# A change to a kernel

A Trainium2 kernel in Tile for eight cores. Each change is traced through the code before it is run; then its result is given, and at the end why.

## The inputs

From the reference program:

~~~python
kernel_name = 'mk_macaron_d1_jaxref_r4_7e7b45'
_drawn_inputs = setup_float32
def setup_float32(seed: int=0):
    np.random.seed(seed)
    _w = jnp.asarray
    def _L0_attn_setup():
        import jax, jax.numpy as jnp
        import numpy as np
        DT = 0.01
        DAMP_MIN = 0.0005
        BATCH, SEQ, D_IN, N_STATE = (16, 512, 256, 128)
        key = jax.random.key(0)
        k1, k2, k3, k4, k5 = jax.random.split(key, 5)
        u = jax.random.normal(k1, (BATCH, SEQ, D_IN), jnp.float32)
        A_real = jnp.minimum(jax.random.normal(k2, (N_STATE,), jnp.float32) * 0.1 - DAMP_MIN, -DAMP_MIN)
        A_imag = jax.random.normal(k3, (N_STATE,), jnp.float32)
        B = jax.random.normal(k4, (N_STATE, D_IN), jnp.float32) * 0.02
        C = jax.random.normal(k5, (D_IN, N_STATE), jnp.float32) * 0.02
        return {'u': u, 'A_real': A_real, 'A_imag': A_imag, 'B': B, 'C': C}
    _L0_attn_in = _L0_attn_setup()
    def _L0_ffn_setup():
        import jax, jax.numpy as jnp
        import numpy as np
        B, S, D, E, F = (2, 512, 256, 8, 1024)
        key = jax.random.key(0)
        ks = jax.random.split(key, 4)
        return {'hidden_states': jax.random.normal(ks[0], (B, S, D), dtype=jnp.float32), 'Wr': jax.random.normal(ks[1], (D, E), dtype=jnp.float32) * (1.0 / np.sqrt(D)), 'W1': jax.random.normal(ks[2], (E, D, F), dtype=jnp.float32) * (1.0 / np.sqrt(D)), 'b1': jnp.zeros((E, F), dtype=jnp.float32), 'W2': jax.random.normal(ks[3], (E, F, D), dtype=jnp.float32) * (1.0 / np.sqrt(F)), 'b2': jnp.zeros((E, D), dtype=jnp.float32)}
    _L0_ffn_in = _L0_ffn_setup()
    _d = {'L0_attn_u': _L0_attn_in['u'], 'L0_attn_A_real': _L0_attn_in['A_real'], 'L0_attn_A_imag': _L0_attn_in['A_imag'], 'L0_attn_B': _L0_attn_in['B'], 'L0_attn_C': _L0_attn_in['C'], 'L0_ffn_Wr': _L0_ffn_in['Wr'], 'L0_ffn_W1': _L0_ffn_in['W1'], 'L0_ffn_b1': _L0_ffn_in['b1'], 'L0_ffn_W2': _L0_ffn_in['W2'], 'L0_ffn_b2': _L0_ffn_in['b2']}
    _x0 = _d['L0_attn_u']
    _d['L0_attn_u'] = jax.random.normal(jax.random.fold_in(jax.random.key(0), 1), (1, 4096, 256), dtype=_x0.dtype)
    del _x0
    return _d
def setup_float32(seed=0):
    import zlib
    import numpy as np
    out = dict(_drawn_inputs(seed))
    spreads = {'L0_ffn_b1': (0.0, 0.279), 'L0_ffn_b2': (0.0, 0.1)}
    factors = {}
    for name, (base, spread) in spreads.items():
        noise = np.random.default_rng([zlib.crc32(name.encode()), seed]).standard_normal(out[name].shape)
        drawn = base * np.exp(spread * noise) if base else spread * noise
        out[name] = jnp.asarray(drawn.astype(out[name].dtype))
    for name, factor in factors.items():
        out[name] = (out[name] * factor).astype(out[name].dtype)
    return out
def setup_inputs():
    return {k: jnp.asarray(v).astype(jnp.bfloat16) for k, v in setup_float32(0).items()}
~~~

## The kernel

This version passes the check below. Parts that the changes do not touch are left out, as marked.

~~~python
import math
from concourse import mybir
import concourse.bass as bass
from concourse.libnrt import PhysicalAddress, get_dma_mask_from_physical, logical_to_physical_core_id
F32 = mybir.dt.float32
BF16 = mybir.dt.bfloat16
F16 = mybir.dt.float16
ALU = mybir.AluOpType
ACTF = mybir.ActivationFunctionType
AX = mybir.AxisListType
E = 8
CAP = 64
def input_shard_spec():
    return {"L0_attn_u": (None, ("core_a", "core_b", "hbm"), None)}
class K:
    def __init__(self, tc, ins, outs, const, work, psum):
        self.tc, self.nc, self.ins, self.outs = tc, tc.nc, ins, outs
        self.c, self.w, self.ps = const, work, psum
    def bank(self, name, shape=None, dtype=F32, tag="h"):
        shape = shape or [128, 512]
        return self.ps.tile(shape, dtype, name=name, tag=tag)
    def loads(self):
        nc, c, ins = self.nc, self.c, self.ins
        self.x = c.tile([128, 4, 256], BF16, name="x")
        xin = ins["L0_attn_u"][0].rearrange("(p j) d -> p j d", j=4)
        for h in range(2):
            nc.sync.dma_start(out=self.x[:, 2 * h:2 * h + 2], in_=xin[:, 2 * h:2 * h + 2])
        self.wr = c.tile([128, 2, 8], BF16, name="wr")
        nc.scalar.dma_start(out=self.wr[:], in_=ins["L0_ffn_Wr"].rearrange("(k p) e -> p k e", p=128))
        self.bmat = c.tile([128, 256], BF16, name="bmat")
        self.cmat = c.tile([128, 2, 128], BF16, name="cmat")
        self.b1r = c.tile([64, 128], BF16, name="b1r")
        self.ari = c.tile([128, 2], BF16, name="ari")
        self.w1 = c.tile([128, 8, 2, 1024], BF16, name="w1")
        self.w2 = c.tile([128, 8, 8, 256], BF16, name="w2")
        self.b2 = c.tile([8, 256], BF16, name="b2")
        w1 = lambda e: nc.sync.dma_start(out=self.w1[:, e], in_=ins["L0_ffn_W1"][e].rearrange("(k p) f -> p k f", p=128))
        w1(0)
        for e in range(E):
            if e < E - 1:
                w1(e + 1)
            nc.sync.dma_start(out=self.w2[:, e], in_=ins["L0_ffn_W2"][e].rearrange("(k p) d -> p k d", p=128))
            if e == 0:
                nc.sync.dma_start(out=self.ari[:, 0:1], in_=ins["L0_attn_A_real"].rearrange("(n o) -> n o", o=1))
                nc.sync.dma_start(out=self.ari[:, 1:2], in_=ins["L0_attn_A_imag"].rearrange("(n o) -> n o", o=1))
                nc.sync.dma_start(out=self.b1r[:], in_=ins["L0_ffn_b1"].rearrange("e (k p) -> (e k) p", p=128))
            if e == 3:
                nc.sync.dma_start(out=self.b2[:], in_=ins["L0_ffn_b2"][:, :])
                nc.sync.dma_start(out=self.bmat[:], in_=ins["L0_attn_B"][:, :])
                nc.sync.dma_start(out=self.cmat[:], in_=ins["L0_attn_C"].rearrange("(k p) n -> p k n", p=128))
    def consts(self):
        nc, c = self.nc, self.c
        warm = c.tile([128, 1], F32, name="warm")
        nc.vector.memset(warm[:], 0.0)
        nc.scalar.activation(out=warm[:], in_=warm[:], func=ACTF.Gelu)
        self.ident = c.tile([128, 128], BF16, name="ident")
        nc.gpsimd.memset(self.ident[:], 1.0)
        nc.gpsimd.affine_select(out=self.ident[:], in_=self.ident[:], compare_op=ALU.is_equal, fill=0.0,
                                base=0, pattern=[[-1, 128]], channel_multiplier=1)
        self.ltri = c.tile([128, 128], BF16, name="ltri")
        nc.gpsimd.memset(self.ltri[:], 1.0)
        nc.gpsimd.affine_select(out=self.ltri[:], in_=self.ltri[:], compare_op=ALU.is_gt, fill=0.0,
                                base=0, pattern=[[1, 128]], channel_multiplier=-1)
        self.ones = c.tile([128, 128], BF16, name="ones")
        nc.vector.memset(self.ones[:], 1.0)
        self.idle = c.tile([128, 512], BF16, name="idle")
        nc.vector.memset(self.idle[:], 0.0)
        self.ones16 = c.tile([128, 64], F16, name="ones16")
        nc.vector.memset(self.ones16[:], 1.0)
        self.iota = c.tile([128, 512], F16, name="iota")
        nc.gpsimd.iota(self.iota[:], pattern=[[256, 8], [1, 64]], base=0, channel_multiplier=0,
                       allow_small_or_imprecise_dtypes=True)
        self.e256 = c.tile([1, 4, 8], BF16, name="e256")
        nc.gpsimd.iota(self.e256[:], pattern=[[0, 4], [256, 8]], base=0, channel_multiplier=0,
                       allow_small_or_imprecise_dtypes=True)
        self.rev = c.tile([128, 8], F32, name="rev")
        nc.gpsimd.iota(self.rev[:], pattern=[[-1, 8]], base=8, channel_multiplier=0,
                       allow_small_or_imprecise_dtypes=True)
        self.full = c.tile([128, 8], F32, name="full")
        nc.gpsimd.iota(self.full[:], pattern=[[256, 8]], base=CAP, channel_multiplier=0,
                       allow_small_or_imprecise_dtypes=True)
        self.ends = c.tile([1, 2, 8], F32, name="ends")
        nc.gpsimd.iota(self.ends[:, 0], pattern=[[1, 8]], base=1, channel_multiplier=0,
                       allow_small_or_imprecise_dtypes=True)
        nc.gpsimd.iota(self.ends[:, 1], pattern=[[-1, 8]], base=8, channel_multiplier=0,
                       allow_small_or_imprecise_dtypes=True)
        self.ptsc = c.tile([128, 8], F32, name="ptsc")
        for s in range(2):
            nc.gpsimd.iota(self.ptsc[64 * s:64 * s + 64, :], pattern=[[256, 8]], base=0, channel_multiplier=1,
                           allow_small_or_imprecise_dtypes=True)
        self.mhalf = c.tile([128, 4], F32, name="mhalf")
        nc.gpsimd.memset(self.mhalf[:], -0.5)
    def warm(self, n):
        for _ in range(n):
            t = self.bank("idle_out")
            self.nc.tensor.matmul(t[:], lhsT=self.ones[:], rhs=self.idle[:], start=True, stop=True)
    def consts2(self):
        nc, c = self.nc, self.c
        bps = self.bank("bps", [128, 64], BF16)
        nc.tensor.transpose(bps[:], self.b1r[:], self.ident[0:64, 0:64])
        self.b1 = c.tile([128, 8, 8], F32, name="b1")
        nc.vector.tensor_copy(out=self.b1[:].rearrange("p e k -> p (e k)"), in_=bps[:])
    def consts3(self):
        nc, c = self.nc, self.c
        self.bt = c.tile([128, 2, 128], BF16, name="bt")
        self.ct = c.tile([128, 266], BF16, name="ct")
        tp = self.bank("tpb", [128, 2, 2, 128], BF16, tag="m")
        for k in range(2):
            nc.tensor.transpose(tp[:, 0, k], self.bmat[:, k * 128:(k + 1) * 128], self.ident[:])
            nc.tensor.transpose(tp[:, 1, k], self.cmat[:, k, :], self.ident[:])
        nc.scalar.copy(out=self.bt[:], in_=tp[:, 0])
        nc.scalar.copy(out=self.ct[:, 0:256].rearrange("p (k d) -> p k d", k=2), in_=tp[:, 1])
    def consts4(self):
        nc = self.nc
        cw = self.bank("cw", [128, 10], tag="m")
        for i in range(4):
            nc.tensor.matmul(cw[:], lhsT=self.cmat[:, i % 2, :], rhs=self.wrh[:, i // 2, i % 2, :], start=(i == 0), stop=(i == 3))
        nc.scalar.copy(out=self.ct[:, 256:266], in_=cw[:])
    def tables(self):
        nc, c = self.nc, self.c
        g = nc.gpsimd
        TT = lambda o, a, b, op: g.tensor_tensor(out=o, in0=a, in1=b, op=op)
        t = lambda n, *w: c.tile([128, *(w or (1,))], F32, name=n)
# ... lines 124 to 138 left out
    def tables_a(self):
        nc, c = self.nc, self.c
        g = nc.gpsimd
        TT = lambda o, a, b, op: g.tensor_tensor(out=o, in0=a, in1=b, op=op)
        t = lambda n, *w: c.tile([128, *(w or (1,))], F32, name=n)
# ... lines 144 to 163 left out
    def cmul(self, eng, out, x, p, L, s=""):
        t = lambda n, *w: self.c.tile([128, *w], F32, name=n + s, tag=n + s)
        s1, s2 = t("s1", 2, 256), t("s2", 2, 256)
        eng.tensor_tensor(out=s1[:, :, 0:L], in0=x, in1=p[:, 0:1].to_broadcast([128, 2, L]), op=ALU.mult)
        eng.tensor_tensor(out=s2[:, :, 0:L], in0=x[:, ::-1], in1=p[:, 1:2].to_broadcast([128, 2, L]), op=ALU.mult)
        eng.tensor_tensor(out=out[:, 0], in0=s1[:, 0, 0:L], in1=s2[:, 0, 0:L], op=ALU.subtract)
        eng.tensor_tensor(out=out[:, 1], in0=s1[:, 1, 0:L], in1=s2[:, 1, 0:L], op=ALU.add)
    def tables_b(self):
        nc, c = self.nc, self.c
        g = nc.gpsimd
        TT = lambda o, a, b, op: g.tensor_tensor(out=o, in0=a, in1=b, op=op)
        t = lambda n, *w: c.tile([128, *(w or (1,))], F32, name=n)
# ... lines 176 to 182 left out
        L = 1
# ... lines 184 to 188 left out
    def tables_v(self):
        nc, u, rt = self.nc, self.u, self.rt
        lo, hi = slice(1, 257), slice(257, 513)
        m = self.c.tile([128, 2, 256], F32, name="um")
        pr, pi = u[:, 0, 256:257], u[:, 1, 256:257]
        nc.scalar.activation(out=m[:, 0], in_=u[:, 1, lo], func=ACTF.Copy, scale=pi)
        nc.scalar.activation(out=m[:, 1], in_=u[:, 1, lo], func=ACTF.Copy, scale=pr)
        nc.scalar.activation(out=rt[:, hi], in_=rt[:, lo], func=ACTF.Copy, scale=rt[:, 256:257])
        self.um = m
    def tables_v2(self):
        nc, u, m = self.nc, self.u, self.um
        lo, hi = slice(1, 257), slice(257, 513)
        pr, pi = u[:, 0, 256:257], u[:, 1, 256:257]
        nc.vector.scalar_tensor_tensor(out=u[:, 0, hi], in0=u[:, 0, lo], scalar=pr, in1=m[:, 0], op0=ALU.mult, op1=ALU.subtract)
        nc.vector.scalar_tensor_tensor(out=u[:, 1, hi], in0=u[:, 0, lo], scalar=pi, in1=m[:, 1], op0=ALU.mult, op1=ALU.add)
    def tables_c(self):
        u, rt, c = self.u, self.rt, self.c
        TT = lambda o, a, b, op: self.nc.gpsimd.tensor_tensor(out=o, in0=a, in1=b, op=op)
        rev = lambda ap: ap[:, ::-1].rearrange("n (p j) -> n j p", j=4)
        self.atv = c.tile([128, 2, 4, 128], BF16, name="atv")
        for i in range(2):
            TT(self.atv[:, i], rev(u[:, i, 0:512]), rev(rt[:, 0:512]), ALU.mult)
    def tables_d(self):
        nc, c = self.nc, self.c
        g = nc.gpsimd
        TT = lambda o, a, b, op: g.tensor_tensor(out=o, in0=a, in1=b, op=op)
        t = lambda n, *w: c.tile([128, *(w or (1,))], F32, name=n)
# ... lines 216 to 228 left out
    def tables_e(self):
        nc, c = self.nc, self.c
        g = nc.gpsimd
        cr = self.cr
        t = lambda n, *w: c.tile([128, *(w or (1,))], F32, name=n)
# ... lines 234 to 241 left out
    def tables_late(self):
        nc, c = self.nc, self.c
        self.ub = c.tile([128, 2, 512], F16, name="ub")
        self.ubt = c.tile([128, 2, 512], F32, name="ubt")
        ui = self.u[:, 1, 0:512]
        nc.scalar.activation(out=self.ubt[:, 0], in_=ui, func=ACTF.Copy, scale=self.nbi[:])
        nc.scalar.activation(out=self.ubt[:, 1], in_=ui, func=ACTF.Copy, scale=self.be[:, 0:1])
    def tables_ub(self):
        for i in range(2):
            self.nc.vector.scalar_tensor_tensor(out=self.ub[:, i], in0=self.u[:, 0, 0:512], scalar=self.be[:, i:i + 1], in1=self.ubt[:, i],
                                                op0=ALU.mult, op1=ALU.add)
    def tables_kt(self):
        nc = self.nc
        self.kt = self.c.tile([128, 2, 4, 128], BF16, name="kt")
        tp = self.bank("tpk", [128, 2, 4, 128], BF16, tag="m")
        for i in range(2):
            for j in range(4):
                nc.tensor.transpose(tp[:, i, j], self.atv[:, i, j], self.ident[:])
        nc.scalar.copy(out=self.kt[:], in_=tp[:])
    def rstd_of(self, var, s, n):
        g = self.nc.gpsimd
        rstd = self.w.tile([128, n], F32, name=f"rstd{s}")
        ve = self.w.tile([128, n], F32, name=f"ve{s}")
        g.tensor_scalar(out=ve[:], in0=var, scalar1=1e-5, scalar2=0.0, op0=ALU.add, op1=ALU.add)
        g.tensor_tensor(out=rstd[:], in0=ve[:], in1=self.mhalf[:, 0:n], op=ALU.pow)
        return rstd
    def xj(self, j):
        return self.acc[j // 2][:, j % 2]
    def add_x(self):
        nc = self.nc
        self.acc = [self.bank(f"acc{h}", [128, 2, 256], tag=f"acc{h}") for h in range(2)]
        for j in range(4):
            nc.tensor.matmul(self.xj(j), lhsT=self.ident[:], rhs=self.x[:, j], start=(j % 2 == 0), stop=False, skip_group_check=True)
    def first_logits(self):
        nc, c, V = self.nc, self.c, self.nc.vector
        xt = self.w.tile([128, 2, 2, 2, 128], BF16, name="xtr1")
        sps = self.bank("sps", [128, 8], tag="m")
        for h in range(2):
            tp = self.bank(f"txr1{h}", [128, 2, 2, 128], BF16)
            if h == 0:
                for k in range(2):
                    nc.tensor.matmul(sps[:], lhsT=self.ones[:], rhs=self.wr[:, k, :], start=(k == 0), stop=(k == 1))
            for k in range(2):
                for j in range(2):
                    nc.tensor.transpose(tp[:, k, j], self.x[:, 2 * h + j, k * 128:(k + 1) * 128], self.ident[:])
            nc.scalar.copy(out=xt[:, h], in_=tp[:])
        st = self.w.tile([128, 2, 6], F32, name="str")
        var = self.var1 = self.w.tile([128, 4, 2], F32, name="var1")
        ssum = c.tile([128, 8], F32, name="ssum")
        wrc = c.tile([128, 2, 10], F32, name="wrc")
        self.wrh = c.tile([128, 2, 2, 10], BF16, name="wrh")
        V.memset(wrc[:, :, 8], -1.0 / 256)
        V.memset(wrc[:, :, 9], -1.0 / 4096)
        V.tensor_scalar(out=ssum[:], in0=sps[:], scalar1=-1.0 / 256, scalar2=None, op0=ALU.mult)
        V.bn_stats(out=st[:, 0], in_=self.x[:, 0])
        V.tensor_tensor(out=wrc[:, :, 0:8], in0=self.wr[:], in1=ssum[:].unsqueeze(1).to_broadcast([128, 2, 8]), op=ALU.add)
        V.bn_stats(out=st[:, 1], in_=self.x[:, 1])
        V.tensor_copy(out=self.wrh[:, 0], in_=wrc[:])
        V.bn_aggr(out=var[:, 0], in_=st[:, 0])
        V.tensor_tensor(out=self.wrh[:, 1], in0=wrc[:], in1=self.wrh[:, 0], op=ALU.subtract)
        V.bn_aggr(out=var[:, 1], in_=st[:, 1])
        self.ident16 = c.tile([128, 128], F16, name="ident16")
        V.tensor_copy(out=self.ident16[:], in_=self.ident[:])
        lps = self.bank("lps1", [128, 4, 10], tag="m")
        for j in range(4):
            for i in range(4):
                nc.tensor.matmul(lps[:, j], lhsT=xt[:, j // 2, i % 2, j % 2], rhs=self.wrh[:, i // 2, i % 2, :], start=(i == 0), stop=(i == 3))
        return lps
    def ffn(self, lps, s, hook, mid):
        nc, w = self.nc, self.w
        V = nc.vector
        b3 = lambda ap: ap.unsqueeze(2).to_broadcast([128, 4, 8])
        be_ = lambda ap: ap.unsqueeze(1).to_broadcast([128, 4, 8])
        t8 = lambda n, dt=F32: w.tile([128, 4, 8], dt, name=f"{n}{s}")
        t4 = lambda n: w.tile([128, 4], F32, name=f"{n}{s}")
        src = self.xj if s == 2 else (lambda j: self.x[:, j])
        nm = w.tile([128, 4, 2], F32, name=f"nm{s}")
        var = self.var1 if s == 1 else w.tile([128, 4, 2], F32, name=f"var{s}")
# ... lines 320 to 325 left out
        else:
            lgs = t8("lgs")
            lg = lgs[:]
            V.tensor_tensor(out=lg, in0=lps[:, :, 0:8], in1=self.lx[:], op=ALU.add)
            V.tensor_tensor(out=nm[:], in0=lps[:, :, 8:10], in1=self.lxm[:], op=ALU.add)
        mx = t4("mx")
        V.tensor_reduce(out=mx[:], in_=lg, axis=AX.X, op=ALU.max)
        d, oh = t8("d"), t8("oh", BF16)
        V.tensor_tensor(out=d[:], in0=lg, in1=b3(mx[:]), op=ALU.subtract)
        key, km = t8("key"), t4("km")
        V.scalar_tensor_tensor(out=key[:], in0=d[:], scalar=0.0, in1=be_(self.rev[:]), op0=ALU.is_ge, op1=ALU.mult)
        V.tensor_reduce(out=km[:], in_=key[:], axis=AX.X, op=ALU.max)
        V.tensor_tensor(out=oh[:], in0=key[:], in1=b3(km[:]), op=ALU.is_equal)
        pps = self.bank(f"pps{s}", [128, 4, 8], tag="y")
        ohv = oh[:].rearrange("p (s j) e -> p s j e", j=2)
        pv = pps[:].rearrange("p (s j) e -> p s j e", j=2)
        nc.tensor.matmul(pps[:], lhsT=self.ones[0:1, :], rhs=self.e256[:], start=True, stop=False, skip_group_check=True)
        self.warm(1 if s == 1 else 2)
        nc.tensor.matmul(pps[:], lhsT=self.ltri[:], rhs=oh[:], start=False, stop=False, skip_group_check=True)
        nc.tensor.matmul(pv[:, :, 1, :], lhsT=self.ones[:], rhs=ohv[:, :, 0, :], start=False, stop=True, skip_group_check=True)
        self.warm(2 if s == 1 else 4)
        pe, col = t8("pe"), t4("col")
        if s == 2:
            st = w.tile([128, 2, 6], F32, name=f"stf{s}")
            for j in range(2):
                V.bn_stats(out=st[:, j], in_=src(j))
            for j in range(2):
                V.bn_aggr(out=var[:, j], in_=st[:, j])
        V.tensor_tensor(out=pe[:], in0=pps[:], in1=oh[:], op=ALU.mult)
        V.tensor_reduce(out=col[:], in_=pe[:], axis=AX.X, op=ALU.add)
        junk = w.tile([128, 256], BF16, name=f"junk{s}")
# ... lines 357 to 363 left out
        xc = w.tile([128, 4, 256], BF16, name=f"xc{s}")
        for j in [2 * h + i for h in hs for i in range(2)]:
            nc.scalar.activation(out=xc[:, j], in_=src(j), func=ACTF.Identity, bias=nm[:, j, 0:1])
        P = w.tile([128, 4, 512], F16, name=f"P{s}", tag="P")
        xg = w.tile([128, 2, 8, 2, 64], BF16, name=f"xg{s}", tag="xg")
        gps = {}
        for h in hs:
            for j in (2 * h, 2 * h + 1):
                V.tensor_scalar(out=P[:, j], in0=self.iota[:], scalar1=col[:, j:j + 1], scalar2=rstd[h][:, j % 2:j % 2 + 1], op0=ALU.is_equal, op1=ALU.mult)
            gp = [self.bank(f"gps{s}{h}{q}", [128, 2, 256]) for q in range(2)]
            gps[h] = gp
            for q in range(2):
                for i in range(2):
                    k, c = (q, i) if h == hs[0] else (i, q)
                    for j in range(2):
                        nc.tensor.matmul(gp[q][:, i], lhsT=xc[:, 2 * h + j, k * 128:(k + 1) * 128], rhs=P[:, 2 * h + j, 256 * c:256 * c + 256],
                                         start=(j == 0), stop=(j == 1))
        th, num, dn, p05 = t8("th"), t8("num"), t8("dn"), t4("p05")
        for h in range(2):
            V.tensor_tensor(out=th[:, 2 * h:2 * h + 2], in0=d[:, 2 * h:2 * h + 2], in1=rstd[h][:].unsqueeze(2).to_broadcast([128, 2, 8]), op=ALU.mult)
        split = lambda ap: ap.rearrange("p k (e r) -> p k e r", r=64)
        a, b = hs
        V.tensor_copy(out=xg[:, 0, :, a, :], in_=gps[a][0][:].rearrange("p k (e r) -> p (k e) r", r=64))
        nc.scalar.copy(out=xg[:, 1, :, a, :], in_=gps[a][1][:].rearrange("p k (e r) -> p (k e) r", r=64))
        nc.scalar.copy(out=xg[:, :, 0:4, b, :], in_=split(gps[b][0][:]))
        V.tensor_copy(out=xg[:, :, 4:8, b, :], in_=split(gps[b][1][:]))
        if s == 1:
            self.consts2()
        PT = w.tile([128, 8, 256], BF16, name=f"PT{s}", tag="PT")
        oht = w.tile([8, 4, 128], BF16, name=f"oht{s}")
        ctb = w.tile([128, 2, 256], F16, name=f"ctb{s}")
        nc.scalar.activation(out=th[:], in_=th[:], func=ACTF.Tanh, scale=0.5)
        ctp = self.bank(f"ctp{s}", [128, 2, 2, 128], tag="m")
        dgs = [[w.tile([128, 128], F16, name=f"dg{s}{i}{j}") for j in range(4)] for i in range(2)]
        ohp = t8("ohp", BF16)
        def weights0(j):
            nc.scalar.activation(out=dgs[0][j][:], in_=self.ident16[:], func=ACTF.Copy, scale=col[:, j:j + 1])
        def weights1():
            V.tensor_scalar(out=num[:], in0=th[:], scalar1=1.0, scalar2=None, op0=ALU.add)
            V.tensor_scalar(out=dn[:], in0=th[:], scalar1=-1.0, scalar2=1.0, op0=ALU.mult, op1=ALU.add)
            V.reciprocal(out=dn[:], in_=dn[:])
            V.tensor_tensor(out=num[:], in0=num[:], in1=dn[:], op=ALU.mult)
        def weights2():
            V.tensor_reduce(out=p05[:], in_=num[:], axis=AX.X, op=ALU.add)
            V.tensor_scalar(out=p05[:], in0=p05[:], scalar1=2.0, scalar2=None, op0=ALU.mult)
            V.reciprocal(out=p05[:], in_=p05[:])
            V.tensor_tensor(out=ohp[:], in0=oh[:], in1=b3(p05[:]), op=ALU.mult)
        def weights2b():
            for j in range(4):
                V.tensor_scalar(out=dgs[1][j][:], in0=self.ident16[:], scalar1=p05[:, j:j + 1], scalar2=None, op0=ALU.mult)
        def weights3():
            for i in range(2):
                for j in range(4):
                    h = j // 2
                    nc.tensor.matmul(ctp[64 * h:64 * h + 64, i, j % 2], lhsT=self.ones16[:], rhs=dgs[i][j][:], start=True, stop=True)
            nc.scalar.copy(out=ctb[:].rearrange("p i t -> p (i t)"), in_=ctp[:].rearrange("p i j t -> p (i j t)"))
        def weights4():
            otp = self.bank(f"otp{s}", [8, 4, 128], BF16, tag="m")
            for j in range(4):
                nc.tensor.transpose(otp[:, j], ohp[:, j], self.ident[:])
            nc.scalar.copy(out=oht[:], in_=otp[:])
        ysb = w.tile([128, 8, 256], BF16, name=f"ysb{s}", tag="ysb")
        hts = {}
        def slots(e):
            V.scalar_tensor_tensor(out=PT[:, e], in0=ctb[:, 0], scalar=self.ptsc[:, e:e + 1], in1=ctb[:, 1], op0=ALU.is_equal, op1=ALU.mult)
        def up(e):
            hb = w.tile([128, 8, 128], BF16, name=f"hb{s}{e}", tag="hb")
            ht = w.tile([128, 8, 128], BF16, name=f"ht{s}{e}", tag="ht")
            hts[e] = ht
            for q in range(2):
                hp = self.bank(f"hp{s}{e}{q}", [128, 4, 128])
                for f in range(4):
                    for k in range(2):
                        ff = 4 * q + f
                        nc.tensor.matmul(hp[:, f], lhsT=self.w1[:, e, k, ff * 128:(ff + 1) * 128],
# ... lines 439 to 441 left out
                nc.scalar.activation(out=ht[:, 4 * q:4 * q + 4], in_=hb[:, 4 * q:4 * q + 4], func=ACTF.Gelu)
        def down(e):
            ht = hts.pop(e)
            yp = self.bank(f"yp{s}{e}", [128, 256], tag="y")
            for f in range(8):
                nc.tensor.matmul(yp[:], lhsT=ht[:, f], rhs=self.w2[:, e, f], start=(f == 0), stop=(f == 7))
            nc.scalar.copy(out=ysb[:, e], in_=yp[:])
        def back(e, hs):
            for j in range(2):
                for h in hs:
                    nc.tensor.matmul(self.acc[h][:, j], lhsT=PT[64 * h:64 * h + 64, e, j * 128:(j + 1) * 128],
                                     rhs=ysb[64 * h:64 * h + 64, e], start=False, stop=(e == 7), skip_group_check=True)
        cnt = w.tile([1, 2, 2, 8], F32, name=f"cnt{s}")
        flag = w.tile([1, 2, 2], mybir.dt.int32, name=f"flag{s}")
        def spilled():
            fps = self.bank(f"fps{s}", [1, 32], tag="m")
            nc.tensor.matmul(fps[:], lhsT=self.ones[:, 0:1], rhs=oh[:].rearrange("p j e -> p (j e)"), start=True, stop=True)
            nc.scalar.copy(out=cnt[:].rearrange("o h j e -> o (h j e)"), in_=fps[:])
        def spilled2():
            top = w.tile([1, 8], F32, name=f"top{s}")
            last = w.tile([1, 2, 2, 8], F32, name=f"last{s}")
            V.tensor_tensor(out=cnt[:, :, 0], in0=cnt[:, :, 0], in1=cnt[:, :, 1], op=ALU.add)
            V.tensor_tensor(out=top[:], in0=cnt[:, 0, 0], in1=cnt[:, 1, 0], op=ALU.max)
            for i in range(2):
                V.scalar_tensor_tensor(out=last[:, i], in0=top[:].unsqueeze(1).to_broadcast([1, 2, 8]), scalar=float(CAP * (i + 1)), in1=self.ends[:],
                                       op0=ALU.is_gt, op1=ALU.mult)
            V.tensor_reduce(out=flag[:], in_=last[:], axis=AX.X, op=ALU.max)
        early = {6: (0,), 7: (1, 2)} if s == 1 else {}
        for e in range(E):
            up(e)
            for q in early.get(e, ()):
                back(q, (0, 1))
            if e >= 1:
                down(e - 1)
            if e == 1:
                weights1()
# ... lines 478 to 480 left out
                weights0(2 * e - 1)
            if e == 2:
                weights2()
            if e == 3:
                weights2b()
                spilled2()
            if e == 4:
                weights3()
            if e == 6:
                weights4()
            for q in {5: (0, 1, 2), 6: (3,), 7: (4, 5, 6, 7)}.get(e, ()):
                slots(q)
            hook(e)
        for e in range(sum(map(len, early.values())), 6):
            back(e, (0, 1))
        self.spill(s, flag, pe, col, p05, xc, rstd)
        for j in range(4):
            nc.tensor.matmul(self.xj(j), lhsT=oht[:, j], rhs=self.b2[:], start=False, stop=False, skip_group_check=True)
        down(7)
        back(6, (0, 1))
        for h in range(2):
            back(7, (h,))
        hook(8)
    def spill(self, s, flag, pe, col, p05, xc, rstd):
        nc, w, tc = self.nc, self.w, self.tc
        n = nc.values_load(flag[:, 0, 0:1], min_val=0, max_val=8)
        with tc.If(n > 0, preferred_fallthrough_block=False):
            first = 8 - nc.values_load(flag[:, 0, 1:2], min_val=1, max_val=8)
            n2 = nc.values_load(flag[:, 1, 0:1], min_val=0, max_val=8)
            self.spill_slots(s, first, n, col, p05, xc, rstd)
            with tc.If(n2 > 0, preferred_fallthrough_block=False):
                first = 8 - nc.values_load(flag[:, 1, 1:2], min_val=1, max_val=8)
                self.spill_all(s, first, n2, pe, p05, xc, rstd)
    def spill_slots(self, s, first, n, col, p05, xc, rstd):
        nc, w, tc, V = self.nc, self.w, self.tc, self.nc.vector
        with tc.For_i(first, n) as e:
            one = bass.ds(e, 1)
            cm = w.tile([128, 4], F32, name=f"spc{s}", tag="spc")
            V.tensor_tensor(out=cm[:], in0=col[:], in1=self.full[:, one].to_broadcast([128, 4]), op=ALU.subtract)
            P = w.tile([128, 2, 4, 64], F16, name=f"spP{s}", tag="spP")
            for j in range(4):
                V.tensor_scalar(out=P[:, 0, j], in0=self.iota[:, 0:64], scalar1=cm[:, j:j + 1], scalar2=rstd[j // 2][:, j % 2:j % 2 + 1],
                                op0=ALU.is_equal, op1=ALU.mult)
            gp = self.bank(f"spg{s}", [128, 2, 2, 64])
            for k in range(2):
                for j in range(4):
                    nc.tensor.matmul(gp[:, k, j // 2], lhsT=xc[:, j, k * 128:(k + 1) * 128], rhs=P[:, 0, j], start=(j % 2 == 0), stop=(j % 2 == 1))
            xg = w.tile([128, 2, 128], BF16, name=f"spg{s}", tag="spg")
            nc.scalar.copy(out=xg[:], in_=gp[:].rearrange("p k h r -> p k (h r)"))
            for j in range(4):
                V.tensor_scalar(out=P[:, 1, j], in0=self.iota[:, 0:64], scalar1=cm[:, j:j + 1], scalar2=p05[:, j:j + 1],
                                op0=ALU.is_equal, op1=ALU.mult)
            hb = w.tile([128, 8, 128], BF16, name=f"sphb{s}", tag="sphb")
            ht = w.tile([128, 8, 128], BF16, name=f"spht{s}", tag="spht")
            for q in range(2):
                hp = self.bank(f"spu{s}{q}", [128, 4, 128])
                for f in range(4 * q, 4 * q + 4):
                    for k in range(2):
# ... lines 539 to 542 left out
                nc.scalar.activation(out=ht[:, 4 * q:4 * q + 4], in_=hb[:, 4 * q:4 * q + 4], func=ACTF.Gelu)
            tp = self.bank(f"spt{s}", [128, 2, 128])
            for j in range(4):
                h = j // 2
                nc.tensor.matmul(tp[64 * h:64 * h + 64, j % 2], lhsT=P[:, 1, j], rhs=self.ident16[:], start=True, stop=True)
            PT = w.tile([128, 2, 128], BF16, name=f"spPT{s}", tag="spPT")
            V.tensor_copy(out=PT[:], in_=tp[:])
            yp = self.bank(f"spy{s}", [128, 256])
            for f in range(8):
                nc.tensor.matmul(yp[:], lhsT=ht[:, f], rhs=self.w2[:, one, f].rearrange("p o d -> p (o d)"), start=(f == 0), stop=(f == 7))
            yo = w.tile([128, 256], BF16, name=f"spo{s}", tag="spo")
            V.tensor_copy(out=yo[:], in_=yp[:])
            for j in range(2):
                for h in range(2):
                    nc.tensor.matmul(self.acc[h][:, j], lhsT=PT[64 * h:64 * h + 64, j], rhs=yo[64 * h:64 * h + 64],
                                     start=False, stop=False, skip_group_check=True)
    def spill_all(self, s, first, n, pe, p05, xc, rstd):
        nc, w, tc = self.nc, self.w, self.tc
        over = w.tile([128, 4, 8], F32, name=f"spv{s}", tag="spv")
        lim = w.tile([128, 8], F32, name=f"spl{s}", tag="spl")
        nc.vector.tensor_scalar(out=lim[:], in0=self.full[:], scalar1=float(CAP), scalar2=None, op0=ALU.add)
        nc.vector.tensor_tensor(out=over[:], in0=pe[:], in1=lim[:].unsqueeze(1).to_broadcast([128, 4, 8]), op=ALU.is_ge)
        wt = w.tile([128, 4, 8], F32, name=f"spw{s}", tag="spw")
        nc.vector.tensor_tensor(out=wt[:], in0=over[:], in1=p05[:].unsqueeze(2).to_broadcast([128, 4, 8]), op=ALU.mult)
        xn = w.tile([128, 4, 256], BF16, name=f"spx{s}", tag="spx")
        for j in range(4):
            nc.vector.tensor_scalar(out=xn[:, j], in0=xc[:, j], scalar1=rstd[j // 2][:, j % 2:j % 2 + 1], scalar2=None, op0=ALU.mult)
        xt = w.tile([128, 2, 4, 128], BF16, name=f"spt{s}", tag="spt")
        for k in range(2):
            tp = self.bank(f"spp{s}{k}", [128, 4, 128], BF16)
            for j in range(4):
                nc.tensor.transpose(tp[:, j], xn[:, j, k * 128:(k + 1) * 128], self.ident[:])
            nc.vector.tensor_copy(out=xt[:, k], in_=tp[:])
        with tc.For_i(first, n) as e:
            one = bass.ds(e, 1)
            ht = w.tile([128, 8, 512], BF16, name=f"sph{s}", tag="sph")
            bs = w.tile([128, 8], F32, name=f"spb{s}", tag="spb")
            nc.vector.tensor_copy(out=bs[:].unsqueeze(1), in_=self.b1[:, one])
            ws = w.tile([128, 4], F32, name=f"sps{s}", tag="sps")
            nc.vector.tensor_copy(out=ws[:].unsqueeze(2), in_=wt[:, :, one])
            for f in range(8):
                hp = self.bank(f"spq{s}{f}")
                for k in range(2):
                    nc.tensor.matmul(hp[:], lhsT=self.w1[:, one, k, f * 128:(f + 1) * 128].rearrange("p o f -> p (o f)"),
                                     rhs=xt[:, k].rearrange("d j p -> d (j p)"), start=(k == 0), stop=(k == 1))
                nc.scalar.activation(out=ht[:, f], in_=hp[:], func=ACTF.Gelu, bias=bs[:, f:f + 1])
            for j in range(4):
                yp = self.bank(f"spy{s}{j}", [128, 256])
                for f in range(8):
                    nc.tensor.matmul(yp[:], lhsT=ht[:, f, j * 128:(j + 1) * 128], rhs=self.w2[:, one, f].rearrange("p o d -> p (o d)"),
                                     start=(f == 0), stop=(f == 7))
                yo = w.tile([128, 256], BF16, name=f"spo{s}{j}", tag="spo")
                nc.vector.tensor_scalar(out=yo[:], in0=yp[:], scalar1=ws[:, j:j + 1], scalar2=None, op0=ALU.mult)
                nc.tensor.matmul(self.xj(j), lhsT=self.ident[:], rhs=yo[:], start=False, stop=False, skip_group_check=True)
    def ssm(self):
        nc, w, tc, g = self.nc, self.w, self.tc, self.nc.gpsimd
        V = nc.vector
        s0, i0 = self.rstd, self.irstd
        xc = w.tile([128, 4, 256], F16, name="xcs")
        st = w.tile([128, 4, 6], F32, name="sts")
        pair = lambda n, *a: [w.tile([128, 2, *a], F32, name=f"{n}{h}") for h in range(2)]
        mv, nb, ve, ratio = pair("mv", 2), pair("nbs"), pair("ves"), pair("ratio")
        sd = w.tile([128, 4], F32, name="sds")
        self.lx = w.tile([128, 4, 8], F32, name="lx")
        self.lxm = w.tile([128, 4, 2], F32, name="lxm")
        for h in range(2):
            for j in range(2):
                V.bn_stats(out=st[:, 2 * h + j], in_=self.xj(2 * h + j))
            for j in range(2):
                V.bn_aggr(out=mv[h][:, j], in_=st[:, 2 * h + j])
# ... lines 613 to 615 left out
        for j in range(4):
            nc.scalar.activation(out=xc[:, j], in_=self.xj(j), func=ACTF.Identity, bias=nb[j // 2][:, j % 2:j % 2 + 1], scale=s0[j // 2][:, j % 2:j % 2 + 1])
        for h in range(2):
            g.tensor_tensor(out=ve[h][:], in0=ve[h][:], in1=i0[h][:], op=ALU.mult)
            g.tensor_tensor(out=sd[:, 2 * h:2 * h + 2], in0=ve[h][:], in1=ratio[h][:], op=ALU.mult)
        dg = [w.tile([128, 128], F16, name=f"dgs{j}") for j in range(4)]
        kts = [w.tile([128, 2, 128], F16, name=f"kts{j}") for j in range(4)]
# ... lines 623 to 626 left out
        self.warm(6)
        gp = self.bank("gp", [128, 2, 256], tag="y")
        tx = [self.bank(f"txs{k}", [128, 4, 128]) for k in range(2)]
        xt = w.tile([128, 2, 4, 128], F16, name="xts")
        def G(j):
            for i in range(2):
                nc.tensor.matmul(gp[:, i], lhsT=kts[j][:, i], rhs=xc[:, j], start=(j == 0 and i == 0), stop=(j == 3), skip_group_check=True)
        def T(j):
            for k in range(2):
                nc.tensor.matmul(tx[k][:, j], lhsT=xc[:, j, k * 128:(k + 1) * 128], rhs=dg[j][:], start=True, stop=True)
        T(0)
        T(1)
        for k in range(2):
            nc.scalar.copy(out=xt[:, k, 0:2], in_=tx[k][:, 0:2])
        G(0)
        G(1)
# ... lines 643 to 646 left out
        for k in range(2):
            nc.scalar.copy(out=xt[:, k, 2:4], in_=tx[k][:, 2:4])
        es = w.tile([128, 2], F32, name="es")
        ej = w.tile([128, 256], F32, name="ej")
        for i in range(2):
            V.scalar_tensor_tensor(out=ej[:], in0=gp[:, i], scalar=1.0, in1=self.bmat[:], op0=ALU.mult, op1=ALU.mult,
                                   accum_out=es[:, i:i + 1])
        wps = [self.bank(f"wp{i}", [128, 4, 128]) for i in range(2)]
        for wp in wps:
            for k in range(2):
                nc.tensor.matmul(wp[:].rearrange("n j p -> n (j p)"), lhsT=self.bt[:, k], rhs=xt[:, k].rearrange("d j p -> d (j p)"),
                                 start=(k == 0), stop=(k == 1))
        lps = self.bank("lps2", [128, 2, 4, 10], tag="m")
        for j in range(4):
            for n, (q, k) in enumerate((q, k) for q in range(2) for k in range(2)):
                nc.tensor.matmul(lps[:, 0, j], lhsT=xt[:, k, j], rhs=self.wrh[:, q, k], start=(j == 0 and n == 0), stop=(n == 3), skip_group_check=True)
        every = w.tile([128, 8, 2], F32, name="every")
        with tc.collective(replica_groups=[list(range(8))], shared_outs=[every[:]], sems=1) as cc:
# ... lines 665 to 668 left out
        hc = w.tile([128, 2, 512], BF16, name="hc")
        v = [w.tile([128, 512], F32, name=f"v{i}") for i in range(2)]
        gs = [w.tile([128, 512], BF16, name=f"g{i}") for i in range(2)]
        wsb = w.tile([128, 4, 128], F32, name="wsb")
        nc.scalar.copy(out=wsb[:], in_=wps[1][:])
        g.tensor_tensor(out=tv(v[1][:]), in0=wsb[:].rearrange("n j p -> n p j"), in1=tv(self.u[:, 1, 0:512]), op=ALU.mult)
        V.tensor_tensor(out=tv(v[0][:]), in0=wps[0][:].rearrange("n j p -> n p j"), in1=tv(self.u[:, 0, 0:512]), op=ALU.mult)
# ... lines 676 to 678 left out
        hin = w.tile([128, 2], F32, name="hin")
        hj = w.tile([128, 16], F32, name="hj")
# ... lines 681 to 683 left out
        for i in range(2):
# ... lines 685 to 689 left out
            self.warm((6, 3)[i])
            for o, cs in ((lambda j: lps[:, 1, j], slice(256, 266)), (self.xj, slice(0, 256))):
                for j in (2, 3, 0, 1):
                    nc.tensor.matmul(o(j), lhsT=hc[:, i, j:512:4], rhs=self.ct[:, cs], start=False, stop=(i == 1 and cs.start == 256), skip_group_check=True)
        return lps[:, 1]
    def finish(self):
        nc, tc = self.nc, self.tc
        res = self.c.tile([128, 2, 2, 256], BF16, name="res")
        groups = [((1,), (h,)) for h in range(2)] + [((r, r + 1), (h,)) for h in range(2) for r in (4, 2, 6)]
        every = [self.c.tile([128, len(rs), len(hs), 2, 256], BF16, name=f"allout{q}") for q, (rs, hs) in enumerate(groups)]
        out = self.outs[0][0].rearrange("(r p h j) d -> p r h (j d)", r=8, p=128, h=2)
        nc.scalar.copy(out=res[:, 0], in_=self.acc[0][:])
        nc.vector.tensor_copy(out=res[:, 1], in_=self.acc[1][:])
        with tc.collective(replica_groups=[list(range(8))], shared_outs=[t[:] for t in every], sems=len(groups)) as cc:
            for arm in tc.SwitchCoreId([mybir.EngineType.Pool], n=128):
# ... lines 705 to 719 left out
        with tc.If(self.spid == 0):
            for h in range(2):
                nc.sync.dma_start(out=out[:, 0, h], in_=res[:, h].rearrange("p j d -> p (j d)"))
            for q, ((r, *_), (h,)) in enumerate(groups):
                n = len(groups[q][0])
                nc.sync.dma_start(out=out[:, r:r + n, h], in_=every[q][:].rearrange("p r h j d -> p (r h) (j d)"))
def kernel(tc, ins, outs):
    with tc.sbuf_pool(name="const", bufs=1) as const, tc.sbuf_pool(name="work", bufs=1) as work, \
            tc.psum_pool(name="psum", bufs=1) as psum:
        orig = work.tile
        def wtile(shape, dtype, name=None, tag=None):
            return orig(shape, dtype, name=name, tag=tag or name, bufs={"hb": 2, "ht": 3}.get(tag, 1))
        class W: tile = staticmethod(wtile)
        porig = psum.tile
        def ptile(shape, dtype, name=None, tag=None):
            return porig(shape, dtype, name=name, tag=tag, bufs={"h": 4}.get(tag, 1))
# ... lines 736 to 741 left out
        ET = mybir.EngineType
        def hook(e):
            if e == 3:
                k.consts3()
            if e == 4:
                k.tables_d()
            if e == 5:
                k.consts4()
                k.tables_v()
            if e == 6:
                k.tables_v2()
                k.tables_c()
                k.tables_e()
            if e == 7:
                k.tables_late()
                k.s0sq = [k.w.tile([128, 2], F32, name=f"s0sq{h}") for h in range(2)]
                k.irstd = [k.w.tile([128, 2], F32, name=f"irstd{h}") for h in range(2)]
                for h in range(2):
                    tc.nc.vector.reciprocal(out=k.irstd[h][:], in_=k.rstd[h][:])
                    tc.nc.vector.tensor_tensor(out=k.s0sq[h][:], in0=k.rstd[h][:], in1=k.rstd[h][:], op=ALU.mult)
                k.tables_ub()
            if e == 8:
                k.tables_kt()
        def mid():
            k.tables()
            k.tables_a()
            k.tables_b()
# ... lines 769 to 777 left out
~~~

## The check

Each version is built for the chip and then run in the instruction-level simulator with its race detector on. The run must end, and the outputs must be finite and agree with the reference within bounds. A version can fail by a data race, a semaphore race, a deadlock, NaN or inf, wrong values, a read of memory that it has not written, or a refusal by the build. The simulator fills memory that was never written with NaN and refuses most reads of bytes that still belong to an earlier tile. Tile gives a tile its slot at its first write; tiles of one tag take their slots in the order in which the code first writes them, while other ready work may be reordered; a deadlock over slots is found when the kernel is built.

## Change 1, to the kernel above

~~~diff
--- before.py
+++ after.py
@@ -33,7 +33,7 @@
         self.ari = c.tile([128, 2], BF16, name="ari")
         self.w1 = c.tile([128, 8, 2, 1024], BF16, name="w1")
         self.w2 = c.tile([128, 8, 8, 256], BF16, name="w2")
-        self.b2 = c.tile([8, 256], BF16, name="b2")
+        self.b2 = c.tile([128, 256], BF16, name="b2")
         w1 = lambda e: nc.sync.dma_start(out=self.w1[:, e], in_=ins["L0_ffn_W1"][e].rearrange("(k p) f -> p k f", p=128))
         w1(0)
         for e in range(E):
@@ -45,7 +45,8 @@
                 nc.sync.dma_start(out=self.ari[:, 1:2], in_=ins["L0_attn_A_imag"].rearrange("(n o) -> n o", o=1))
                 nc.sync.dma_start(out=self.b1r[:], in_=ins["L0_ffn_b1"].rearrange("e (k p) -> (e k) p", p=128))
             if e == 3:
-                nc.sync.dma_start(out=self.b2[:], in_=ins["L0_ffn_b2"][:, :])
+                for j in range(4):
+                    nc.scalar.dma_start(out=self.b2[32 * j:32 * j + 8], in_=ins["L0_ffn_b2"][:, :])
                 nc.sync.dma_start(out=self.bmat[:], in_=ins["L0_attn_B"][:, :])
                 nc.sync.dma_start(out=self.cmat[:], in_=ins["L0_attn_C"].rearrange("(k p) n -> p k n", p=128))
     def consts(self):
@@ -98,6 +99,8 @@
         nc, c = self.nc, self.c
         bps = self.bank("bps", [128, 64], BF16)
         nc.tensor.transpose(bps[:], self.b1r[:], self.ident[0:64, 0:64])
+        self.ohp = c.tile([128, 4, 32], BF16, name="ohp")
+        nc.gpsimd.memset(self.ohp[:], 0.0)
         self.b1 = c.tile([128, 8, 8], F32, name="b1")
         nc.vector.tensor_copy(out=self.b1[:].rearrange("p e k -> p (e k)"), in_=bps[:])
     def consts3(self):
@@ -390,12 +393,11 @@
         if s == 1:
             self.consts2()
         PT = w.tile([128, 8, 256], BF16, name=f"PT{s}", tag="PT")
-        oht = w.tile([8, 4, 128], BF16, name=f"oht{s}")
+        oht = w.tile([128, 128], BF16, name=f"oht{s}")
         ctb = w.tile([128, 2, 256], F16, name=f"ctb{s}")
         nc.scalar.activation(out=th[:], in_=th[:], func=ACTF.Tanh, scale=0.5)
         ctp = self.bank(f"ctp{s}", [128, 2, 2, 128], tag="m")
         dgs = [[w.tile([128, 128], F16, name=f"dg{s}{i}{j}") for j in range(4)] for i in range(2)]
-        ohp = t8("ohp", BF16)
         def weights0(j):
             nc.scalar.activation(out=dgs[0][j][:], in_=self.ident16[:], func=ACTF.Copy, scale=col[:, j:j + 1])
         def weights1():
@@ -407,7 +409,7 @@
             V.tensor_reduce(out=p05[:], in_=num[:], axis=AX.X, op=ALU.add)
             V.tensor_scalar(out=p05[:], in0=p05[:], scalar1=2.0, scalar2=None, op0=ALU.mult)
             V.reciprocal(out=p05[:], in_=p05[:])
-            V.tensor_tensor(out=ohp[:], in0=oh[:], in1=b3(p05[:]), op=ALU.mult)
+            V.tensor_tensor(out=self.ohp[:, :, 0:8], in0=oh[:], in1=b3(p05[:]), op=ALU.mult)
         def weights2b():
             for j in range(4):
                 V.tensor_scalar(out=dgs[1][j][:], in0=self.ident16[:], scalar1=p05[:, j:j + 1], scalar2=None, op0=ALU.mult)
@@ -418,9 +420,8 @@
                     nc.tensor.matmul(ctp[64 * h:64 * h + 64, i, j % 2], lhsT=self.ones16[:], rhs=dgs[i][j][:], start=True, stop=True)
             nc.scalar.copy(out=ctb[:].rearrange("p i t -> p (i t)"), in_=ctp[:].rearrange("p i j t -> p (i j t)"))
         def weights4():
-            otp = self.bank(f"otp{s}", [8, 4, 128], BF16, tag="m")
-            for j in range(4):
-                nc.tensor.transpose(otp[:, j], ohp[:, j], self.ident[:])
+            otp = self.bank(f"otp{s}", [128, 128], BF16, tag="m")
+            nc.tensor.transpose(otp[:], self.ohp[:].rearrange("p j e -> p (j e)"), self.ident[:])
             nc.scalar.copy(out=oht[:], in_=otp[:])
         ysb = w.tile([128, 8, 256], BF16, name=f"ysb{s}", tag="ysb")
         hts = {}
@@ -454,9 +455,9 @@
         cnt = w.tile([1, 2, 2, 8], F32, name=f"cnt{s}")
         flag = w.tile([1, 2, 2], mybir.dt.int32, name=f"flag{s}")
         def spilled():
-            fps = self.bank(f"fps{s}", [1, 32], tag="m")
-            nc.tensor.matmul(fps[:], lhsT=self.ones[:, 0:1], rhs=oh[:].rearrange("p j e -> p (j e)"), start=True, stop=True)
-            nc.scalar.copy(out=cnt[:].rearrange("o h j e -> o (h j e)"), in_=fps[:])
+            fps = self.bank(f"fps{s}", [128, 32], tag="m")
+            nc.tensor.matmul(fps[:], lhsT=self.ones[:], rhs=oh[:].rearrange("p j e -> p (j e)"), start=True, stop=True)
+            nc.scalar.copy(out=cnt[:].rearrange("o h j e -> o (h j e)"), in_=fps[0:1])
         def spilled2():
             top = w.tile([1, 8], F32, name=f"top{s}")
             last = w.tile([1, 2, 2, 8], F32, name=f"last{s}")
@@ -493,10 +494,11 @@
             hook(e)
         for e in range(sum(map(len, early.values())), 6):
             back(e, (0, 1))
+        for j in (0, 2, 1, 3):
+            nc.tensor.matmul(self.xj(j), lhsT=oht[32 * j:32 * j + 8], rhs=self.b2[32 * j:32 * j + 8], start=False, stop=False, skip_group_check=True,
+                             tile_position=(32 * j, 0))
+        down(7)
         self.spill(s, flag, pe, col, p05, xc, rstd)
-        for j in range(4):
-            nc.tensor.matmul(self.xj(j), lhsT=oht[:, j], rhs=self.b2[:], start=False, stop=False, skip_group_check=True)
-        down(7)
         back(6, (0, 1))
         for h in range(2):
             back(7, (h,))
~~~

### Trace

1. The diff, in order.
 - `loads`: `self.b2` grows from [8, 256] to [128, 256] BF16. Four DMAs on the scalar queue write rows 0-7, 32-39, 64-71 and 96-103, replacing one on sync.
 - `consts2`: new const tile `self.ohp` [128, 4, 32] BF16, zeroed by gpsimd.
 - `ffn`: `oht` becomes [128, 128]; the per-call `ohp` is removed.
 - `weights2`: writes `self.ohp[:, :, 0:8]`.
 - `weights4`: one 128x128 transpose into `otp` (tag "m") in place of four.
 - `spilled`: `fps` becomes [128, 32], with `lhsT=self.ones[:]`; row 0 is copied.
 - Tail: four K=8 matmuls at `tile_position=(32 * j, 0)`, in order 0, 2, 1, 3, then `down(7)`, both now ahead of `spill`.

2. `b2`. For j=0 the rows are 0:8, for j=1 32:40, for j=3 96:104. Each DMA source is [8, 256], and so is each destination. The readers are `self.b2[32 * j:32 * j + 8]`, exactly the written rows; rows 8-31 of each group stay unwritten and no line reads them. A free size of 512 bytes is reserved on all partitions at either height, so space does not change. The scalar queue may issue plain DMAs. Each read depends on its own DMA by tile access, and Tile emits that wait.

3. `self.ohp`. Is it zeroed before weights2 in both calls? `consts2()` runs only for s=1, textually before the expert loop where `weights2()` is called at e == 2. The memset covers all [128, 4, 32]. At s=1, columns 0:8 of each j are then overwritten from `oh` ([128, 4, 8]) times `b3(p05[:])` ([128, 4, 8]), which match. At s=2 the same tile is reused: columns 8:32 are still zero, and 0:8 are rewritten. That second write must follow the s=1 transpose, a write-after-read that Tile tracks on the one tile. The new bytes are 256, against 64 twice removed plus `oht` falling from 1024 to 256 twice, so space shrinks.

4. `weights4`. Flattened, column 32j+e of `self.ohp` holds weight (j, e). The transpose gives `otp[32j+e, t]`, with BF16 in and BF16 out. Its output is 256 bytes per partition, within one 2 KiB bank, unit step and even length. The scalar copy fills all 128 rows of `oht`. For j=3, `oht[96:104]` is [8, 128], the transposed weights of row block 3. In the old code `oht[:, 3]` was the same matrix. The values agree.

5. `spilled`. `ones[:]` is [128, 128], so M=128 and every output row carries the column sums; `fps[0:1]` is the old [1, 32]. The zero region now spans four quadrants of the "m" bank. Could that clear another open group? `tag="m"` has one slot, so no other "m" tile is live in that bank. 128 bytes per partition fit. The scalar engine may read PSUM. This place is sound.

6. The moved `down(7)` and `spill`. `down(7)` pops `hts[7]`, written by `up(7)`; its `yp` takes tag "y", whose earlier user, `down(6)`'s bank, is freed by the copy into `ysb`. `spill` uses banks of tag "h" and accumulates into `acc`. All its arguments exist by then: `p05` from e=2, `flag` from `spilled2` at e=3. Addition into `acc` with `start=False` does not depend on order beyond rounding. No tag order turns back, so no slot cycle appears.

7. Operand legality of the tail. lhsT and rhs start at partitions 0, 32, 64 and 96, and the row position equals the start partition; the Trainium skill's TensorE page asks for exactly this, at 0/32/64/96. The output starts at partition 0, column position 0. M=128 and N=256 FP32 is 1024 bytes, half a bank. `skip_group_check=True` stays.

8. Banks of the tail. `xj(j)` is `self.acc[j // 2][:, j % 2]`. So the sequence is: j=0, rows 0-31, bank acc0; j=2, rows 64-95, bank acc1; j=1, rows 32-63, bank acc0; j=3, rows 96-127, bank acc1. Old code read all four from row 0, one row tile, so each matmul had to follow the other in the array. Now each sits on a separate row group. Is anything keeping j=0 and j=1 apart, both writing acc0 over all four quadrants?

9. By hand: the TensorE page states that matmuls on distinct row groups run concurrently, starting about 4 ns apart. With N=256 a warm matmul streams for about 107 ns. j=0 starts at 0, j=2 about 4, j=1 about 8, j=3 about 12 ns. At 8 ns j=0 still has most of its columns to write into acc0 while j=1 writes acc0 too. The single matmul between them, j=2, lies on rows 64-95 and does not hold j=1 back. In-order start and end does not keep the write streams out of the same cycle. j=2 and j=3 meet the same way in acc1. Disjoint columns do not help, since the conflict is by bank and quadrant.

10. Could Tile close it? All four are on TensorE, where queue order is all that Tile gives; no semaphore is placed between j=0 and j=1. The PSUM page says different row tiles may not access one bank at the same time and leaves it to software; the collision is reported for such pairs at four or more columns, and 256 is far above.

11. Neighbours. The preceding `back(5, (0, 1))` puts rows 0-63 on acc0 and rows 64-127 on acc1. j=0 and j=1 share row groups with its h=0 part, and j=2 and j=3 with its h=1 part, so those pairs queue behind each other in the array. In `back` each bank has a single row tile: acc0 from rows 0-63, acc1 from rows 64-127. Only the new quartet breaks that pairing. `down(7)` afterwards uses all 128 rows and a different bank.

12. Weighing. DMAs, zero padding, transpose, count and the moved spill all hold by their lines. What remains is two row tiles in each accumulator bank with no ordering between them, in both ffn calls. The interleaved order 0, 2, 1, 3 separates adjacent issues but not overlapping streams. The expected first failure is a PSUM bank conflict between j=0 and j=1 in acc0 during the first `ffn`. The doubt is whether the detector counts row tiles of one queue.

Verdict before the run: it fails with a data race (chance of passing: 36 in 100).

### Result

The version failed with a data race.

~~~text
concourse.bass_interp.WorkerRaceCondition: Worker process crashed during simulation: 1 (exit code 1), 2 (exit code 1), 3 (exit code 1), 4 (exit code 1), 5 (exit code 1), 6 (exit code 1), 7 (exit code 1), 8 (exit code 1)
Worker 1 raised bass_rust.PsumBankConflict: PSUM bank conflict (core 0): PE WRITE(acc0_235) and the earlier PE WRITE(acc0_235) both use PSUM bank 5, partitions 0-31, and nothing orders them: the earlier instruction is PE instruction #568 and engine PE is only synchronized with PE instructions through #510. PSUM collision: two Tensor Engine matmuls from different row tiles (stationary operands at SBUF partitions 0 and 32, tiling mode 32x128) write the same PSUM bank quadrant (partitions 0-127 and 0-127) without ordering. The PE array runs different row tiles of one tiling mode concurrently; on  [cut]
Prior Instruction I-865 :  PE Matmult out=[dt.float32@acc0_235_set:[[512, 128], [1, 256]]] in=[dt.bfloat16@b2_118_set:[[256, 8], [1, 256]], dt.bfloat16@oht1_426_set:[[128, 8], [1, 128]]] start_tensor_calc=False stop_tensor_calc=False tile_size=(32, 128) tile_position=(0, 0) ldweights=False  layer=timed_kernel
Current Instruction I-867 :  PE Matmult out=[dt.float32@acc0_235_set+256:[[512, 128], [1, 256]]] in=[dt.bfloat16@b2_118_set+8192:[[256, 8], [1, 256]], dt.bfloat16@oht1_426_set+4096:[[128, 8], [1, 128]]] start_tensor_calc=False stop_tensor_calc=False tile_size=(32, 128) tile_position=(32, 0) ldweights=False  layer=timed_kernel
Prior Instruction Traceback:
File "kernel.py", line 775, in kernel
k.ffn(lps, 1, hook, mid)
File "kernel.py", line 498, in ffn
nc.tensor.matmul(self.xj(j), lhsT=oht[32 * j:32 * j + 8], rhs=self.b2[32 * j:32 * j + 8], start=False, stop=False, skip_group_check=True,
~~~

## Trying a fix

Steps 8 and 9 found it: PE instruction I-865 (j=0, stationary operand at partition 0) and I-867 (j=1, partition 32, output at +256) both write acc0, bank 5, unordered; the text after "concurrently; on" is cut. A repair can give each accumulator bank one row tile for the `b2` product.

~~~diff
--- before.py
+++ after.py
@@ -34,5 +34,6 @@
         self.w1 = c.tile([128, 8, 2, 1024], BF16, name="w1")
         self.w2 = c.tile([128, 8, 8, 256], BF16, name="w2")
-        self.b2 = c.tile([128, 256], BF16, name="b2")
+        self.b2 = c.tile([128, 2, 256], BF16, name="b2")
+        nc.vector.memset(self.b2[:], 0.0)
         w1 = lambda e: nc.sync.dma_start(out=self.w1[:, e], in_=ins["L0_ffn_W1"][e].rearrange("(k p) f -> p k f", p=128))
         w1(0)
@@ -47,5 +48,5 @@
             if e == 3:
                 for j in range(4):
-                    nc.scalar.dma_start(out=self.b2[32 * j:32 * j + 8], in_=ins["L0_ffn_b2"][:, :])
+                    nc.scalar.dma_start(out=self.b2[32 * j:32 * j + 8, j % 2], in_=ins["L0_ffn_b2"][:, :])
                 nc.sync.dma_start(out=self.bmat[:], in_=ins["L0_attn_B"][:, :])
                 nc.sync.dma_start(out=self.cmat[:], in_=ins["L0_attn_C"].rearrange("(k p) n -> p k n", p=128))
@@ -495,7 +496,6 @@
         for e in range(sum(map(len, early.values())), 6):
             back(e, (0, 1))
-        for j in (0, 2, 1, 3):
-            nc.tensor.matmul(self.xj(j), lhsT=oht[32 * j:32 * j + 8], rhs=self.b2[32 * j:32 * j + 8], start=False, stop=False, skip_group_check=True,
-                             tile_position=(32 * j, 0))
+        for h in range(2):
+            nc.tensor.matmul(self.acc[h][:], lhsT=oht[64 * h:64 * h + 64], rhs=self.b2[64 * h:64 * h + 64], start=False, stop=False, skip_group_check=True)
         down(7)
         self.spill(s, flag, pe, col, p05, xc, rstd)
~~~

Rows 0-63 now feed only acc0 and rows 64-127 only acc1, the pairing that `back` uses. The block layout of `b2` keeps j=0 and j=1 apart in columns, and the memset plus the zero columns of `ohp` make every padded product zero. The output is 512 fp32, exactly one bank. `b2` gains 512 bytes per partition, less than the change freed. The remaining risk is a second fault around the moved `down(7)` or the scheduling of the memset. Chance of passing: 87 in 100.

The patched version passed the check.

The run confirms that the patched version builds, stays free of races and agrees with the reference; it was not run on a chip. The patch cures the fault: each accumulator bank takes the `b2` product from a single row tile. It gives up four small matmuls on four row groups for two on 64 rows each, and `b2` needs a memset and 512 more bytes per partition. The single transpose and the moved `down(7)` stay. The three hunks were tested only together.

## Why change 1 failed

The rule is in the Trainium skill's PSUM page: different row tiles may not write one bank quadrant at the same time, and software must order them. Tile gives two TensorE instructions queue order only, and disjoint columns do not help. Before the change `lhsT=oht[:, j]` always began at row 0, one row tile. A chip would be harmed: that page measured error 1004 at four or more columns; here there are 256.

The trace in hindsight. Steps 8 to 10 decided it and hold: the banks by `xj`, row groups running concurrently, and queue order being all that Tile gives. Step 12 named the pair j=0 and j=1 in acc0 of the first `ffn`, and the run stopped there.

The doubt in step 12, whether the detector counts row tiles of one queue, is settled: it does. The acc1 pair was not reported, since the run stopped at acc0; the patched version gives both banks one row tile for the `b2` product and passes.

To carry over. When a change moves K-small matmuls onto separate row tiles, list for each PSUM bank the stationary start partitions that write it, with their tiling modes, and require within one tiling mode one row tile per bank quadrant or an ordering between them; issue order and disjoint columns do not count.
